# A change to a kernel

A Trainium2 kernel in raw Bass for eight cores. Each change is traced through the code before it is run; then its result is given, and at the end why.

## The inputs

From the reference program:

~~~python
kernel_name = 'mk_prb_d1_jaxref_1024_1ae2ae'
def setup_inputs(seed: int = 0):
    np.random.seed(seed)
    _w = jnp.asarray
    def _L0_attn_setup():
        import jax, jax.numpy as jnp
        import numpy as np
        D_MODEL = 1024
        NUM_HEADS = 16
        D_K = D_MODEL // NUM_HEADS
        key = jax.random.key(seed)
        ks = jax.random.split(key, 9)
        B, S = (2, 2048)
        s = 1.0 / np.sqrt(D_MODEL)
        x = jax.random.normal(ks[0], (B, S, D_MODEL), dtype=jnp.float32)
        wq = jax.random.normal(ks[1], (D_MODEL, D_MODEL), dtype=jnp.float32) * s
        wk = jax.random.normal(ks[2], (D_MODEL, D_MODEL), dtype=jnp.float32) * s
        wv = jax.random.normal(ks[3], (D_MODEL, D_MODEL), dtype=jnp.float32) * s
        wo = jax.random.normal(ks[4], (D_MODEL, D_MODEL), dtype=jnp.float32) * s
        bq = jax.random.normal(ks[5], (D_MODEL,), dtype=jnp.float32) * 0.01
        bk = jax.random.normal(ks[6], (D_MODEL,), dtype=jnp.float32) * 0.01
        bv = jax.random.normal(ks[7], (D_MODEL,), dtype=jnp.float32) * 0.01
        bo = jax.random.normal(ks[8], (D_MODEL,), dtype=jnp.float32) * 0.01
        return {'x': x, 'wq': wq, 'bq': bq, 'wk': wk, 'bk': bk, 'wv': wv, 'bv': bv, 'wo': wo, 'bo': bo}
    _L0_attn_in = _L0_attn_setup()
    def _L0_ffn_setup():
        import jax, jax.numpy as jnp
        import numpy as np
        CAPACITY_FACTOR = 0.5
        key = jax.random.key(seed)
        ks = jax.random.split(key, 5)
        B, S, D, F = (4, 4096, 1024, 4096)
        scale_in = 1.0 / np.sqrt(D)
        scale_ff = 1.0 / np.sqrt(F)
        return {'hidden_states': jax.random.normal(ks[0], (B, S, D), dtype=jnp.float32), 'w_router': jax.random.normal(ks[1], (D,), dtype=jnp.float32) * scale_in, 'W1': jax.random.normal(ks[2], (D, F), dtype=jnp.float32) * scale_in, 'b1': jnp.zeros((F,), dtype=jnp.float32), 'W2': jax.random.normal(ks[3], (F, D), dtype=jnp.float32) * scale_ff, 'b2': jnp.zeros((D,), dtype=jnp.float32)}
    _L0_ffn_in = _L0_ffn_setup()
    _d = {
        "L0_attn_x": _L0_attn_in["x"],
        "L0_attn_wq": _L0_attn_in["wq"],
        "L0_attn_bq": _L0_attn_in["bq"],
        "L0_attn_wk": _L0_attn_in["wk"],
        "L0_attn_bk": _L0_attn_in["bk"],
        "L0_attn_wv": _L0_attn_in["wv"],
        "L0_attn_bv": _L0_attn_in["bv"],
        "L0_attn_wo": _L0_attn_in["wo"],
        "L0_attn_bo": _L0_attn_in["bo"],
        "L0_ffn_w_router": _L0_ffn_in["w_router"],
        "L0_ffn_W1": _L0_ffn_in["W1"],
        "L0_ffn_b1": _L0_ffn_in["b1"],
        "L0_ffn_W2": _L0_ffn_in["W2"],
        "L0_ffn_b2": _L0_ffn_in["b2"],
    }
    _x0 = _d["L0_attn_x"]
    _d["L0_attn_x"] = jax.random.normal(jax.random.fold_in(jax.random.key(seed), 1), (32, 2048, 1024), dtype=_x0.dtype)
    del _x0
    return _d
~~~

## The kernel

This version passes the check below. Parts that the changes do not touch are left out, as marked.

~~~python
import contextlib
import numpy as np
import ml_dtypes
import concourse.bass as bass
from concourse.bass import IndirectOffsetOnAxis as IOA
import concourse.mybir as mybir
from concourse.bass_utils import run_bass_kernel_spmd
F32 = mybir.dt.float32
BF16 = mybir.dt.bfloat16
U32 = mybir.dt.uint32
AF = mybir.ActivationFunctionType
ALU = mybir.AluOpType
# ... lines 13 to 18 left out
    def up(self, event=None, n=1):
        self.count += n
        if event is not None:
            self.values[self.name, event] = self.count
        return self.handle, n
    def at(self, event):
        if self.counting:
            return self.handle, 1
        return self.handle, self.values[self.name, event]
    def name_now(self, event):
        self.values[self.name, event] = self.count
    def now(self):
        return self.handle, self.count
PAIRS = 8
CHUNKS = 4
STEPS = 8
ROWSTEPS = PAIRS * CHUNKS * STEPS
W1SLOTS = 8
# ... lines 37 to 43 stand in the diff
    units = [("xt", r, t) for t in range(8)]
# ... lines 45 to 49 left out
def out_projection(r, tiles):
    tiles = list(tiles)
    units = [("ot", r, tiles[0])]
    for i, mt in enumerate(tiles):
        if i + 1 < len(tiles):
# ... lines 55 to 68 stand in the diff
        self.R = R
# ... lines 70 to 76 stand in the diff
        for u in self.after:
            self.step[u] = self.N
        self.order = self.before + [u for f in self.fill for u in f] + self.after
# ... lines 80 to 91 stand in the diff
            return self.step[("fl", r, unit[2], 0)] + 1
# ... lines 93 to 106 stand in the diff
        credit = 0.0
        for l in range(ROWSTEPS):
# ... lines 109 to 112 left out
            while True:
# ... lines 114 to 122 left out
                elif able:
                    queue = stream
                else:
# ... lines 126 to 132 stand in the diff
                self.step[unit] = g
# ... lines 134 to 137 left out
        self.turn = {}
        self.turns = []
# ... lines 140 to 147 left out
        self.token_tiles = [u for u in self.order if u[0] in ("ot", "gt", "xt")]
        self.token_index = {u: n for n, u in enumerate(self.token_tiles)}
# ... lines 150 to 156 stand in the diff
        pool = [[] for _ in range(N + 1)]
        vec = [[] for _ in range(N + 1)]
        act = [[] for _ in range(N + 1)]
        def put(plan, s, *task):
            plan[min(max(s, 0), N)].append(task)
        for n, u in enumerate(self.token_tiles):
            if n < 16:
# ... lines 164 to 172 stand in the diff
            for ch in range(2):
                for f in range(32):
                    i = (2 * r + ch) * 32 + f
                    s = step[self.f1_unit(i - W1SLOTS)] if i >= W1SLOTS else 16 + 2 * i
                    if ch == 0 and f < W1SLOTS and r > 0:
                        s = step[("o", r - 1, 15, 1)]
# ... lines 179 to 185 stand in the diff
            if n >= WQSLOTS:
# ... lines 187 to 198 stand in the diff
                    put(sp, a - 4, "x", r + 1, t)
# ... lines 200 to 241 stand in the diff
    def f2_unit(self, i):
        return ("f2", i // 16, i // 8 % 2, i % 8, 3)
    def wq_units(self, n):
        return (("q", "k", "v")[n % 3], n // 24, n // 3 % 8, 3)
def build_program(S, D, F, R):
    values = {}
    plan = Plan(R)
    _write_program(S, D, F, R, plan, values, True)
    return _write_program(S, D, F, R, plan, values, False)
def _write_program(S, D, F, R, plan, values, counting):
    ST = S // 128
    DT = D // 128
    FT = F // 128
    SEL = S // 2
    NMS = SEL // 128
    N = plan.N
    nc = bass.Bass("TRN2", target_bir_lowering=False)
    est = contextlib.ExitStack()
    def din(name, shape, dt=F32):
        return nc.dram_tensor(name, shape, dt, kind="ExternalInput").ap()
    def scratch(name, shape, dt):
        return nc.dram_tensor(name, shape, dt, kind="Internal").ap()
    x_hbm = din("x", [R, S, D])
    out_hbm = nc.dram_tensor("out", [R, S, D], F32, kind="ExternalOutput").ap()
    wqkv_h = din("wqkv", [24, 128, D])
# ... lines 267 to 279 left out
    wqkvd = scratch("wqkvd", [24, 128, D], BF16)
# ... lines 281 to 283 left out
    xnd = [scratch(f"xnd{k}", [S, D], BF16) for k in range(2)]
    od = scratch("od", [2, S, D], BF16)
    scd = scratch("scd", [1, S], F32)
    combd = scratch("combd", [S, 2], F32)
    out_rows = out_hbm.rearrange("r s d -> (r s) d")
    def signal(name):
        return Signal(est.enter_context(nc.semaphore(name)), name, values, counting)
    def signals(name, n):
        return [signal(f"{name}{k}") for k in range(n)]
    CONST, LATE = signal("CONST"), signal("LATE")
# ... lines 294 to 308 stand in the diff
    bq_sb, bk_sb, b1_sb = sb("bq_sb", [128, DT]), sb("bk_sb", [128, DT]), sb("b1_sb", [128, FT])
    hb1 = sb("hb1", [128, FT])
    b2_sb, wr_sb = sb("b2_sb", [128, D]), sb("wr_sb", [128, D])
    id_sb = sb("id_sb", [128, 128], BF16)
    lt_sb = sb("lt_sb", [128, 128])
# ... lines 314 to 318 left out
    nm, nmr, r1p = sb("nm", [128, ST]), sb("nmr", [128, ST]), sb("r1p", [128, ST])
    r_sb, dots = sb("r_sb", [128, ST]), sb("dots", [128, ST])
    sc = sb("sc", [128, 2, ST])
    gth = sb("gth", [128, ST])
    rka, rkb, rkc = sb("rka", [128, ST]), sb("rkb", [128, ST]), sb("rkc", [128, ST])
    rk_u = sb("rk_u", [128, ST], U32)
    comb_sb = sb("comb_sb", [128, ST, 2])
# ... lines 326 to 328 left out
    wq_sb = sb("wq_sb", [128, WQSLOTS, DT, 128], BF16)
    xn_T = sb("xn_T", [128, DT, S], BF16)
    q_sb, k_sb = sb("q_sb", [128, 2, S], BF16), sb("k_sb", [128, 2, S], BF16)
# ... lines 332 to 344 stand in the diff
        bo_sb = es.enter_context(nc.sbuf_tensor("bo_sb", [128, D], F32))
        oT = es.enter_context(nc.sbuf_tensor("oT", [128, 2, DT, 128], BF16))
        ost = es.enter_context(nc.sbuf_tensor("ost", [128, 2, D], F32))
        sB = es.enter_context(nc.sbuf_tensor("sB", [128, S], F32))
        junk = es.enter_context(nc.sbuf_tensor("junk", [128, S], BF16))
    h_sb = sb("h_sb", [128, FT, 512], BF16)
    y_sb = sb("y_sb", [128, 4, D])
    w2_sb = sb("w2_sb", [128, 2, FT, 128], BF16)
    ps_s = [est.enter_context(nc.psum_tensor(f"ps_s{k}", [128, 1024], F32)) for k in range(2)]
    ps_v = est.enter_context(nc.psum_tensor("ps_v", [128, 2, 512], F32))
    with contextlib.ExitStack() as es:
        ps_t = [es.enter_context(nc.psum_tensor(f"ps_t{k}", [128, DT, 128], BF16)) for k in range(2)]
    ps_f = [est.enter_context(nc.psum_tensor(f"ps_f{k}", [128, 512], F32)) for k in range(2)]
    def step_of(g):
        return g // ROWSTEPS, g // 32 % PAIRS, g // STEPS % CHUNKS, g % STEPS
    def x_tile(r, t):
        return x0[:, t, :] if r == 0 else xst[:, t % 2, :]
# ... lines 362 to 375 stand in the diff
            return ACT.at(("out of bank", turn))
# ... lines 377 to 384 stand in the diff
            if i >= 2:
                eng.wait_ge(*VEC.at(("out of bank", plan.turn[plan.wq_units(3 * i - 4)])))
            eng.dma_start(out=bv_sb[:, i % 2, :], in_=bv_h[i % PAIRS]).then_inc(*BVL[i % 2].up(i, 16))
        def task(t):
            kind = t[0]
            if kind == "tok":
                n = t[1]
# ... lines 392 to 398 stand in the diff
                    src = xnd[u[1] % 2]
                eng.dma_start(out=tok[:, n % TOKSLOTS, :], in_=src[u[2] * 128:(u[2] + 1) * 128, :]).then_inc(*TOK[n % TOKSLOTS].up(n, 16))
            elif kind == "w1":
                i = t[1]
# ... lines 403 to 409 stand in the diff
            elif kind == "w2":
                i = t[1]
# ... lines 412 to 418 stand in the diff
                load_wq(t[1])
# ... lines 420 to 437 left out
            elif kind == "xnst":
                r, k = t[1], t[2]
                eng.wait_ge(*VEC.at(("xn", r, k)))
                if k == 0 and r > 1:
                    eng.wait_ge(*FILL.at(("gt", r - 2, NMS - 1)))
                eng.dma_start(out=xnd[r % 2][k * 128:(k + 1) * 128, :], in_=xnb[:, k % 2, :]).then_inc(*XNST[k % 2].up((r, k), 16))
                XNST[k % 2].name_now(("row", r))
            elif kind == "basest":
# ... lines 446 to 452 stand in the diff
            elif kind == "ostage":
                b = t[1]
                r, p, c, _ = step_of(b * STEPS)
                eng.wait_ge(*VEC.at(("norm", b)))
                if r > 1 and p == 0 and c < 2:
                    eng.wait_ge(*FILL.at(("ot", r - 2, ST - 1)))
# ... lines 459 to 473 stand in the diff
            elif kind == "combld":
                r = t[1]
                eng.wait_ge(*COMBW.at(r))
# ... lines 477 to 480 left out
        eng.dma_start(out=id_sb[:, :], in_=id_h).then_inc(*CONST.up("all", 16))
        for t in range(ST):
            eng.dma_start(out=x0[:, t, :], in_=x_hbm[0, t * 128:(t + 1) * 128, :]).then_inc(*X0[t].up((0, t), 16))
            if t == 4:
# ... lines 485 to 500 stand in the diff
        for sem in BASEST:
# ... lines 502 to 510 stand in the diff
            k = done[0]
            done[0] += 1
            if k >= 2:
                eng.wait_ge(*CONV[k % 2].now())
            eng.dma_start(out=out, in_=in_).then_inc(*CONV[k % 2].up(name, 16))
        def power(r, t):
            eng.wait_ge(*VEC.at(("var", r, t)))
            eng.tensor_tensor(r0[:, t:t + 1], ve[:, t:t + 1], half[:, 0:1], ALU.pow).then_inc(*POOL.up(("pow", r, t)))
        def task(t):
# ... lines 520 to 522 left out
            elif kind == "base":
# ... lines 524 to 527 left out
                eng.tensor_scalar(x_tile(r, k), x_tile(r, k), r1p[:, k:k + 1], nmr[:, k:k + 1], ALU.mult, ALU.add).then_inc(*POOL.up(("base", r, k)))
            elif kind == "gather":
                n = t[1]
# ... lines 531 to 538 stand in the diff
            elif kind == "scatter":
                r, m = t[1], t[2]
                eng.wait_ge(*VEC.at(("gated", r, m)))
                if m == 0:
                    for sem in (() if r == 0 else BASEST):
                        eng.wait_ge(*sem.at(("row", r)))
                eng.indirect_dma_start(
                    out=out_rows, out_offset=IOA(idxu[:, r % 2, m:m + 1], 0), in_=y_sb[:, m % 4, :], in_offset=None,
                    compute_op=ALU.add, element_offset=r * S * D).then_inc(*SCAT[m % 4].up((r, m // 4), 16))
# ... lines 548 to 564 stand in the diff
            elif kind == "cvwq":
                convert(("wq", t[1]), wqkvd[t[1]], wqkv_h[t[1]])
            elif kind == "cvw2":
# ... lines 568 to 584 stand in the diff
        def unit(u):
# ... lines 586 to 591 left out
            if kind in ("q", "k"):
                _, r, p, n = u
# ... lines 594 to 600 stand in the diff
                _, r, p, n = u
# ... lines 602 to 608 stand in the diff
                        mm = eng.matmul(bank[:, i * 128:(i + 1) * 128], xn_T[:, k, kt * 128:(kt + 1) * 128], wq_sb[:, w % WQSLOTS, k, :], start=(k == 0), stop=(k == DT - 1))
            elif kind in ("xt", "ot", "gt"):
# ... lines 611 to 639 stand in the diff
        def score(g):
# ... lines 641 to 671 left out
        for g in range(N):
            if g + 1 < N:
                score(g + 1)
            for u in plan.fill[g]:
                unit(u)
# ... lines 677 to 682 stand in the diff
                eng.activation(attn[:, g % 2, i].rearrange("p a q -> p (a q)"), ps_s[i][:, :], AF.Exp, scale=0.125)._wait_ge(*SCORE.at((g, i))).then_inc(*ACT.up(("exp", g, i)))
# ... lines 684 to 698 left out
        def unit(u):
            if u[0] == "f1":
                gelu(u[1], u[2], u[3])
            elif u[0] == "fl":
                gelu(u[1], u[2], 32 + 2 * u[3])
# ... lines 704 to 714 stand in the diff
        exps(0)
        for g in range(N):
            if g + 1 < N:
                exps(g + 1)
            for u in plan.fill[g]:
# ... lines 720 to 725 stand in the diff
        ACT.name_now(("xnT", 0, t))
    def vector_program(eng):
        def v(inst, event=None):
            if VEC.count:
                inst._wait_ge(*VEC.now())
            inst.then_inc(*VEC.up(event))
# ... lines 732 to 749 left out
            v(eng.tensor_scalar(r1p[:, c], r_sb[:, c], 1.0, None, ALU.add), ("r1p", r, t))
        def dot(r, t):
            c = slice(t, t + 1)
            v(eng.scalar_tensor_tensor(xnb[:, t % 2, :], x_tile(r, t), nm[:, c], wr_sb[:, :], ALU.add, ALU.mult, accum_out=dots[:, c]), ("dot", r, t))
# ... lines 754 to 782 stand in the diff
        def gated(r, m):
            v(eng.tensor_single_scalar(y_sb[:, m % 4, :], y_sb[:, m % 4, :], comb2[:, r % 2, m, 1:2], ALU.mult), ("gated", r, m))
        def hidden(r, ch, f):
            i = f % RING
# ... lines 787 to 793 stand in the diff
            v(eng.scalar_tensor_tensor(h_sb[:, f, :], gs[:, i, :], 1.0, gy[:, i, :], ALU.add, ALU.mult), ("h", r, ch, f))
# ... lines 795 to 798 left out
        def gelu(r, ch, slot, u=None):
            if slot >= 4:
                hidden(r, ch, slot - 4)
# ... lines 802 to 811 stand in the diff
                gelu(u[1], u[2], u[3], u)
# ... lines 813 to 841 left out
            elif kind == "ot":
# ... lines 843 to 854 stand in the diff
                _, r, ch, s, _ = u
                if s == 0 and r + ch > 0:
                    for sem in SCAT:
# ... lines 858 to 866 left out
            v(eng.tensor_tensor(ostg[:, b % 2].rearrange("p q (h c) -> p h q c", h=2), pv[:, :, :, 0:64], rec[:, :, :].unsqueeze(3).to_broadcast([128, 2, 4, 64]), ALU.mult), ("norm", b))
        def task(t):
# ... lines 869 to 873 left out
            elif kind == "dot0":
# ... lines 875 to 887 stand in the diff
            while units and units[0][0] != "xt":
# ... lines 889 to 909 left out
                task(t)
# ... lines 911 to 916 stand in the diff
# ... lines 917 to 922 left out
def _host_layouts(inputs, n_cores):
# ... lines 924 to 926 left out
    D, F = W1.shape
    DT, FT = D // 128, F // 128
    S = x.shape[1]
# ... lines 930 to 949 left out
    B = x.shape[0]
    R = B // n_cores
    return [dict(com, x=np.ascontiguousarray(x[c * R:(c + 1) * R]))
            for c in range(n_cores)]
def kernel(**inputs):
    x = inputs["L0_attn_x"]
    B, S, D = x.shape
    F = inputs["L0_ffn_W1"].shape[1]
# ... lines 958 to 962 left out
~~~

## The check

Each version is built for the chip and then run in the instruction-level simulator with its race detector on. The run must end, and the outputs must be finite and agree with the reference within bounds. A version can fail by a data race, a semaphore race, a deadlock, NaN or inf, wrong values, a read of memory that it has not written, or a refusal by the build. The simulator fills memory that was never written with NaN and refuses most reads of bytes that still belong to an earlier tile. The race detector takes semaphore waits and drains, with what follows from them, as order. Queue order serves between TensorE's matmuls and transposes, except in the row-tile case below; on another engine it does not order a compute instruction's write after an earlier compute instruction's read, whatever the distance. It also counts as data races, when nothing orders them, two engines on one PSUM bank and 32-partition quadrant, reads included; two matmuls from different row tiles of one tiling mode into one bank and quadrant; and two Pool instructions in which different Q7 cores both read or both write the same 16 partitions, the cores being counted from each operand's start partition. A wait on an engine's compute instruction covers its earlier compute instructions. Most reads of SBUF or PSUM bytes last written under another tensor's name are refused, padding included.

## Change 1, to the kernel above

~~~diff
--- before.py
+++ after.py
@@ -37,7 +37,7 @@
 TOKSLOTS = 3
 WQSLOTS = 4
 RING = 4
-COST = {"q": 8, "k": 8, "v": 8, "o": 8, "f1": 8, "f2": 8, "ot": 2, "gt": 2, "xt": 2, "fl": 0}
+COST = {"q": 8, "k": 8, "v": 8, "o": 8, "f1": 8, "f2": 8, "ot": 2, "gt": 2, "xt": 2, "fl": 0, "p7": 1, "o7": 1}
 def row_projections(r, p):
     return [(w, r, p, n) for w in ("q", "k", "v") for n in range(4)]
 def first_projections(r):
@@ -55,14 +55,20 @@
             units.append(("ot", r, tiles[i + 1]))
         units += [("o", r, mt, 0), ("o", r, mt, 1)]
     return units
-def feed_forward(r):
-    units = [("gt", r, m) for m in range(4)]
+def feed_forward(r, ahead):
+    head = ahead[-4:]
+    units = ahead[:-4]
+    for m in range(4):
+        units += head[m:m + 1] + [("gt", r, m)]
     for ch in range(2):
         units += [("f1", r, ch, f) for f in range(32)]
         units += [("fl", r, ch, 0), ("fl", r, ch, 1)]
         if ch == 0:
-            units += [("gt", r, m) for m in range(4, 8)]
-        units += [("f2", r, ch, s, i) for s in range(8) for i in range(4)]
+            units += [("gt", r, m) for m in range(4, 7)]
+        for s in range(8):
+            units += [("f2", r, ch, s, i) for i in range(4)]
+            if ch == 0 and s == 0:
+                units.append(("gt", r, 7))
     return units
 class Plan:
     def __init__(self, R):
@@ -70,7 +76,7 @@
         self.N = R * ROWSTEPS
         self.fill = [[] for _ in range(self.N + 1)]
         self.before = [u for u in first_projections(0)]
-        self.after = out_projection(R - 1, range(12, 16))
+        self.after = [("p7", R - 1, 3)]
         self.step = {u: -1 for u in self.before}
         for r in range(R):
             self.place_row(r)
@@ -80,12 +86,13 @@
         self.banks()
         self.loads()
     def first_ffn(self, r):
-        return r * ROWSTEPS + (37 if r == 0 else 46)
+        return r * ROWSTEPS + (36 if r == 0 else 44)
     def ready(self, unit):
         kind, r = unit[0], unit[1]
         if kind in ("ot", "o"):
-            c = unit[2] // 4
-            return r * ROWSTEPS + 224 + 8 * (c + 1) + 3
+            return self.rows_stored(r, unit[2]) + 3
+        if kind == "p7":
+            return r * ROWSTEPS + 224 + 8 * (unit[2] + 1) + 1
         if kind == "gt":
             return self.first_ffn(r) if unit[2] < 4 else 0
         if kind == "fl" and unit[3] == 1:
@@ -93,14 +100,19 @@
         if kind == "f2":
             return self.step[("f1", r, unit[2], 31)] + 2
         return 0
+    def rows_stored(self, r, mt):
+        if r == self.R - 1 and mt >= 8:
+            return r * ROWSTEPS + 192 + 8 * (mt // 4 + 1)
+        return r * ROWSTEPS + 224 + 8 * (mt // 4 + 1)
     def place_row(self, r):
         stream = []
         if r > 0:
             stream += out_projection(r - 1, range(16))
-        stream += feed_forward(r)
+        stream = feed_forward(r, stream)
         if r == self.R - 1:
-            for c in range(3):
-                stream += out_projection(r, range(4 * c, 4 * c + 4))
+            stream += out_projection(r, [12, 13, 14, 15, 8, 9, 10, 11])
+            stream += out_projection(r, range(8))
+            stream += [("p7", r, 2)] + [("o7", r, mt, n) for mt in range(8, 12) for n in range(2)]
         quota = [row_projections(r, p + 1) for p in range(PAIRS - 1)]
         quota.append(first_projections(r + 1) if r + 1 < self.R else [])
         left = sum(COST[u[0]] for part in [stream, *quota] for u in part)
@@ -126,7 +138,7 @@
                     credit = min(credit, 4.0)
                     break
                 cost = COST[queue[0][0]]
-                if cost > 0 and credit < cost / 2 and not (queue is part and l % 32 >= 28):
+                if cost > 0 and credit < cost / 2 and not (queue is part and l % 32 >= 28) and l < ROWSTEPS - 1:
                     break
                 unit = queue.pop(0)
                 self.fill[g].append(unit)
@@ -150,7 +162,7 @@
     def ln_step(self, r, t):
         return (r - 1) * ROWSTEPS + 16 + 12 * t
     def rank_step(self, r, t):
-        return r * ROWSTEPS + (13 + t if r == 0 else 4 + 2 * t)
+        return r * ROWSTEPS + (12 + t if r == 0 else 4 + 2 * t)
     def loads(self):
         N, R, step = self.N, self.R, self.step
         sp = [[] for _ in range(N + 1)]
@@ -164,9 +176,9 @@
                 continue
             s = step[self.token_tiles[n - TOKSLOTS]]
             if u[0] == "ot":
-                put(sp, max(s, u[1] * ROWSTEPS + 224 + 8 * (u[2] // 4 + 1) + 1), "tok", n)
+                put(sp, max(s, self.rows_stored(u[1], u[2]) + 1), "tok", n)
             elif u[0] == "xt":
-                put(sp, max(s, self.ln_step(u[1], u[2]) + 4), "tok", n)
+                put(sp, max(s, self.ln_step(u[1], u[2]) + 5), "tok", n)
             else:
                 put(pool, max(s, self.rank_step(u[1], 15) + 6), "gather", n)
         for r in range(R):
@@ -179,7 +191,7 @@
                     put(sp, s, "w1", i)
                 for s8 in range(8):
                     i = (2 * r + ch) * 8 + s8
-                    s = step[self.f2_unit(i - 2)] if i >= 2 else 70 + i
+                    s = step[self.f2_unit(i - 2)] if i >= 2 else 78 + i
                     put(sp, s, "w2", i)
             put(sp, step[("f1", r, 1, 31)], "wo", r)
         for n in range(R * PAIRS * 3):
@@ -187,12 +199,14 @@
                 put(sp, step[self.wq_units(n - WQSLOTS)], "wq", n)
             if n % 3 == 2 and n >= 6:
                 put(sp, step[self.wq_units(n - 6)], "bv", n // 3)
-        for g in range(0, N, STEPS):
+        for g in range(0, N - 2 * STEPS, STEPS):
             put(sp, g + STEPS, "ostage", g // STEPS)
         for r in range(R):
             put(sp, step[("f2", r, 1, 7, 3)], "bo", r)
             for mt in range(16):
                 put(pool, step[("o", r, mt, 1)] + 1, "oadd", r, mt)
+                if r == R - 1 and 8 <= mt < 12:
+                    put(pool, step[("o7", r, mt, 1)] + 1, "oadd7", r, mt)
             if r + 1 < R:
                 for t in range(16):
                     a = self.ln_step(r + 1, t)
@@ -200,42 +214,47 @@
                     put(vec, a, "stats", r + 1, t)
                     put(pool, a, "pow", r + 1, t)
                     put(vec, a + 1, "norm", r + 1, t)
-                    put(pool, a + 2, "base", r + 1, t)
-                    put(sp, a + 2, "xnst", r + 1, t)
-                    put(sp, a + 3, "basest", r + 1, t)
-                put(act, self.ln_step(r + 1, 15) + 2, "gate", r + 1)
+                    put(vec, a + 2, "xn", r + 1, t)
+                    put(pool, a + 3, "base", r + 1, t)
+                    put(sp, a + 3, "xnst", r + 1, t)
+                    put(sp, a + 4, "basest", r + 1, t)
+                a = self.ln_step(r + 1, 15)
+                put(act, a + 3, "gate", r + 1)
+                put(vec, a + 3, "turn", r + 1)
+                put(sp, a + 4, "scst", r + 1)
             k0 = self.rank_step(r, 0)
-            put(sp, k0 - 3, "scst", r)
-            put(sp, k0 - 2, "scld", r)
+            put(sp, k0 - (2 if r == 0 else 4), "scld", r)
             for t in range(16):
                 put(vec, self.rank_step(r, t), "rank", r, t)
+                put(pool, self.rank_step(r, t), "comb", r, t)
             k1 = self.rank_step(r, 15)
-            put(vec, k1 + 1, "place", r)
-            put(pool, k1 + 1, "comb", r)
-            put(sp, k1 + 4, "combld", r)
+            put(sp, k1 + 2, "combld", r)
             put(vec, k1 + 5, "index", r)
             for ch in range(2):
                 g = step[("f2", r, ch, 7, 3)]
                 for i in range(4):
-                    put(vec, g + 1, "gated", r, 4 * ch + i)
-                    put(pool, g + 2, "scatter", r, 4 * ch + i)
+                    put(vec, g + 1 + i // 2, "gated", r, 4 * ch + i)
+                    put(pool, g + 2 + i // 2, "scatter", r, 4 * ch + i)
         for t in range(16):
             put(vec, t // 2, "dot0", t)
             put(pool, t // 2 + 1, "base", 0, t)
             put(sp, t // 2 + 2, "basest", 0, t)
         put(act, 9, "gate", 0)
+        put(vec, 8, "turn", 0)
+        put(sp, 9, "scst", 0)
         for k in range(16):
             put(pool, 1 + 3 * k, "cvw1", k)
         for n in range(6, 24):
             put(pool, step[self.wq_units(n - WQSLOTS)] - 10, "cvwq", n)
+        for n in range(4):
+            put(pool, 140 + 4 * n, "cvwq", n)
         for s8 in range(8):
             put(pool, 50 + 6 * s8, "cvw2", s8)
         put(pool, 150, "cvwo", 0)
-        rank = {"pow": 0, "gather": 1, "scatter": 2, "oadd": 2, "comb": 3, "cvw1": 4, "cvwq": 4, "cvw2": 4, "cvwo": 4, "base": 5,
+        rank = {"pow": 0, "gather": 1, "scatter": 1, "oadd": 2, "oadd7": 3, "comb": 3, "cvw1": 4, "cvwq": 4, "cvw2": 4, "cvwo": 4, "base": 5,
                 "tok": 0, "w1": 1, "w2": 1, "wq": 1, "bv": 1, "wo": 1, "bo": 1, "x": 2, "ostage": 3, "scst": 2, "scld": 2, "combld": 2, "xnst": 4, "basest": 4}
         for tasks in sp + pool:
             tasks.sort(key=lambda t: rank[t[0]])
-        sp[N].sort(key=lambda t: t[0] == "tok")
         self.sp, self.pool, self.vec, self.act = sp, pool, vec, act
     def f1_unit(self, i):
         return ("f1", i // 64, i // 32 % 2, i % 32)
@@ -294,15 +313,15 @@
     CONV = signals("CONV", 2)
     X0 = signals("X0", 16)
     XLD, BASEST, XNST = signals("XLD", 2), signals("BASEST", 2), signals("XNST", 2)
-    BASE0, XN0 = signal("BASE0"), signals("XN0", TOKSLOTS)
+    BASE0, XN0 = signals("BASE0", 2), signal("XN0")
     TOK, GATH = signals("TOK", TOKSLOTS), signals("GATH", TOKSLOTS)
-    WQL, BVL = signals("WQL", WQSLOTS), signals("BVL", 2)
+    WQ0, WQL, BVL = signals("WQ0", WQSLOTS), signals("WQL", WQSLOTS), signals("BVL", 2)
     W1L, W2L = signals("W1L", W1SLOTS), signals("W2L", 2)
     WOL, BOL = signal("WOL"), signal("BOL")
     OSTG = signals("OSTG", 2)
-    OADD, SCAT = signals("OADD", 2), signals("SCAT", 4)
+    OADD, OADD7, SCAT = signals("OADD", 2), signal("OADD7"), signals("SCAT", 4)
     SCST, SCLD, COMBW, COMBR = signal("SCST"), signal("SCLD"), signal("COMBW"), signal("COMBR")
-    FILL, SCORE, VALUE = signal("FILL"), signal("SCORE"), signal("VALUE")
+    FILL, SCORE, VALUE, END = signal("FILL"), signal("SCORE"), signal("VALUE"), signal("END")
     ACT, VEC, POOL = signal("ACT"), signal("VEC"), signal("POOL")
     def sb(name, shape, dt=F32):
         return est.enter_context(nc.sbuf_tensor(name, shape, dt))
@@ -332,13 +351,17 @@
     v_sb = sb("v_sb", [128, 2, ST, 2, 66], BF16)
     attn = sb("attn", [128, 2, 2, 2, 512], BF16)
     ostg = sb("ostg", [128, 2, 4, 128], BF16)
+    with nc.sbuf_tensor("xn0", [128, ST, D], BF16) as xn0:
+        pass
     w1_sb = sb("w1_sb", [128, W1SLOTS, DT, 128], BF16)
     wo_sb = w1_sb[:, :, :, :].rearrange("p k a b -> p k (a b)")
+    gy, gs = sb("gy", [128, RING, 512]), sb("gs", [128, RING, 512])
     xst = sb("xst", [128, 2, D])
+    with nc.sbuf_tensor("s16", [2 * ST, 128], F32) as s16:
+        pass
     xnb = sb("xnb", [128, 2, D], BF16)
     tok = sb("tok", [128, TOKSLOTS, D], BF16)
     xng_T = sb("xng_T", [128, DT, 512], BF16)
-    gy, gs = sb("gy", [128, RING, 512]), sb("gs", [128, RING, 512])
     with nc.sbuf_tensor("x0", [128, ST, D], F32) as x0:
         pass
     with contextlib.ExitStack() as es:
@@ -362,14 +385,24 @@
     def landed_x(r, t):
         return X0[t].at((r, t)) if r == 0 else XLD[t % 2].at((r, t))
     def stored_base(r, t):
-        return BASE0.at("all") if r == 0 else BASEST[t % 2].at((r, t))
+        return BASE0[t // 8].at("all") if r == 0 else BASEST[t % 2].at((r, t))
     def wq_index(r, p, w):
         return (r * PAIRS + p) * 3 + w
-    conversions = [("wq", n) for n in range(6)]
+    conversions = [("wq", n) for n in range(4, 6)]
     for tasks in plan.pool:
         conversions += [(t[0][2:], t[1]) for t in tasks if t[0] in ("cvw1", "cvwq", "cvw2", "cvwo")]
     def converted(kind, n):
         return CONV[conversions.index((kind, n)) % 2].at((kind, n))
+    def end_bank(q):
+        if q < 2:
+            return [ps_s[q][:, 0:512], ps_s[q][:, 512:1024]]
+        if q == 2:
+            return [ps_v[:, 0, :], ps_v[:, 1, :]]
+        return [ps_f[(len(plan.turns) + n) % 2][:, :] for n in range(2)]
+    def end_tile(q):
+        return (gy, gs)[q % 2][:, q // 2 * 2:q // 2 * 2 + 2, :].rearrange("p a c -> p (a c)")
+    def weights_there(w):
+        return WQ0[w].at(w) if w < WQSLOTS else WQL[w % WQSLOTS].at(w)
     def emptied(turn):
         u = plan.turns[turn]
         if u[0] == "xt" and u[1] == 0:
@@ -377,8 +410,7 @@
         return VEC.at(("out of bank", turn))
     def sync_program(eng):
         def load_wq(n):
-            if n >= WQSLOTS:
-                eng.wait_ge(*FILL.at(plan.wq_units(n - WQSLOTS)))
+            eng.wait_ge(*FILL.at(plan.wq_units(n - WQSLOTS)))
             eng.wait_ge(*converted("wq", n % 24))
             eng.dma_start(out=wq_sb[:, n % WQSLOTS].rearrange("p k m -> p (k m)"), in_=wqkvd[n % 24]).then_inc(*WQL[n % WQSLOTS].up(n, 16))
         def load_bv(i):
@@ -392,7 +424,7 @@
                 u = plan.token_tiles[n]
                 eng.wait_ge(*FILL.at(plan.token_tiles[n - TOKSLOTS]))
                 if u[0] == "ot":
-                    eng.wait_ge(*OSTG[u[2] // 4 % 2].at((u[1] * PAIRS + 7) * CHUNKS + u[2] // 4))
+                    eng.wait_ge(*OSTG[u[2] // 4 % 2].at(plan.rows_stored(u[1], u[2]) // STEPS - 1))
                     src = od[u[1] % 2]
                 else:
                     eng.wait_ge(*XNST[u[2] % 2].at((u[1], u[2])))
@@ -403,7 +435,9 @@
                 f = i % 32
                 if i >= W1SLOTS:
                     eng.wait_ge(*FILL.at(plan.f1_unit(i - W1SLOTS)))
-                if i % 64 < W1SLOTS and i >= 64:
+                if i < W1SLOTS:
+                    eng.wait_ge(*XN0.at("all"))
+                elif i % 64 < W1SLOTS:
                     eng.wait_ge(*FILL.at(("o", i // 64 - 1, 15, 1)))
                 eng.wait_ge(*converted("w1", f // 2))
                 eng.dma_start(out=w1_sb[:, i % W1SLOTS].rearrange("p k m -> p (k m)"), in_=w1d[f]).then_inc(*W1L[i % W1SLOTS].up(i, 16))
@@ -412,7 +446,7 @@
                 if i >= 2:
                     eng.wait_ge(*FILL.at(plan.f2_unit(i - 2)))
                 else:
-                    eng.wait_ge(*BASE0.at("all"))
+                    eng.wait_ge(*BASE0[1].at("all"))
                 eng.wait_ge(*converted("w2", i % 8))
                 eng.dma_start(out=w2_sb[:, i % 2].rearrange("p f c -> p (f c)"), in_=w2d[i % 8]).then_inc(*W2L[i % 2].up(i, 16))
             elif kind == "wq":
@@ -446,7 +480,7 @@
                 r, k = t[1], t[2]
                 eng.wait_ge(*POOL.at(("base", r, k)))
                 if r == 0:
-                    eng.dma_start(out=out_hbm[r, k * 128:(k + 1) * 128, :], in_=x0[:, k, :]).then_inc(*BASE0.up("all", 16))
+                    eng.dma_start(out=out_hbm[r, k * 128:(k + 1) * 128, :], in_=x0[:, k, :]).then_inc(*BASE0[k // 8].up("all", 16))
                 else:
                     eng.dma_start(out=out_hbm[r, k * 128:(k + 1) * 128, :], in_=xst[:, k % 2, :]).then_inc(*BASEST[k % 2].up((r, k), 16))
                     BASEST[k % 2].name_now(("row", r))
@@ -459,15 +493,15 @@
                 eng.dma_start(out=od[r % 2, c * 512:(c + 1) * 512, p * 128:(p + 1) * 128].rearrange("(q p) d -> p q d", p=128), in_=ostg[:, b % 2]).then_inc(*OSTG[b % 2].up(b, 16))
             elif kind == "scst":
                 r = t[1]
-                eng.wait_ge(*VEC.at(("score", r)))
+                eng.wait_ge(*VEC.at(("turned", r)))
                 if r > 0:
                     eng.wait_ge(*SCLD.at(r - 1))
-                eng.dma_start(out=scd[0].rearrange("(t p) -> p t", p=128), in_=sc[:, r % 2, :], allow_slow_non_contiguous=True).then_inc(*SCST.up(r, 16))
+                eng.dma_start(out=scd[0].rearrange("(t p) -> t p", p=128), in_=s16[r % 2 * ST:(r % 2 + 1) * ST, :]).then_inc(*SCST.up(r, 16))
             elif kind == "scld":
                 r = t[1]
                 eng.wait_ge(*SCST.at(r))
                 if r == 0:
-                    eng.wait_ge(*BASE0.at("all"))
+                    eng.wait_ge(*BASE0[0].at("all"))
                 else:
                     eng.wait_ge(*FILL.at(("f2", r - 1, 1, 7, 3)))
                 eng.dma_start(out=sB[:, :], in_=scd[0].partition_broadcast(128)).then_inc(*SCLD.up(r, 16))
@@ -485,16 +519,13 @@
                 for dst, src in ((bq_sb, bq_h), (bk_sb, bk_h), (b1_sb, b1_h)):
                     eng.dma_start(out=dst[:, :], in_=src).then_inc(*CONST.up("all", 16))
                 load_bv(0)
-        for n in range(WQSLOTS):
-            load_wq(n)
         for dst, src in ((wr_sb, wr_h), (b2_sb, b2_h), (lt_sb, lt_h)):
             eng.dma_start(out=dst[:, :], in_=src).then_inc(*LATE.up("all", 16))
         eng.dma_start(out=comb_sb[:, :, 0:1], in_=tok_h.unsqueeze(2), allow_slow_non_contiguous=True).then_inc(*LATE.up("all", 16))
         load_bv(1)
         for t in range(ST):
             eng.wait_ge(*ACT.at(("xn0", t)))
-            eng.dma_start(out=xnd[0][t * 128:(t + 1) * 128, :], in_=tok[:, t % TOKSLOTS, :]).then_inc(*XN0[t % TOKSLOTS].up(t, 16))
-            XN0[t % TOKSLOTS].name_now(("row", 0))
+            eng.dma_start(out=xnd[0][t * 128:(t + 1) * 128, :], in_=xn0[:, t, :]).then_inc(*XN0.up("all", 16))
         for g in range(N + 1):
             for t in plan.sp[g]:
                 task(t)
@@ -502,9 +533,11 @@
             eng.wait_ge(*sem.at(("row", R - 1)))
         for sem in SCAT:
             eng.wait_ge(*sem.at((R - 1, 1)))
-        for mt in (ST - 2, ST - 1):
+        for mt in (6, 7):
             eng.wait_ge(*OADD[mt % 2].at((R - 1, mt)))
-        eng.wait_ge(*BASE0.at("all"))
+        eng.wait_ge(*OADD7.at("all"))
+        for sem in BASE0:
+            eng.wait_ge(*sem.at("all"))
     def pool_program(eng):
         done = [0]
         def convert(name, out, in_):
@@ -531,8 +564,11 @@
                 _, r, m = plan.token_tiles[n]
                 eng.wait_ge(*VEC.at(("index", r)))
                 eng.wait_ge(*FILL.at(plan.token_tiles[n - TOKSLOTS]))
-                for sem in (XN0 if r == 0 else XNST):
-                    eng.wait_ge(*sem.at(("row", r)))
+                if r == 0:
+                    eng.wait_ge(*XN0.at("all"))
+                else:
+                    for sem in XNST:
+                        eng.wait_ge(*sem.at(("row", r)))
                 eng.indirect_dma_start(
                     out=tok[:, n % TOKSLOTS, :], out_offset=None, in_=xnd[r % 2],
                     in_offset=IOA(idxu[:, r % 2, m:m + 1], 0)).then_inc(*GATH[n % TOKSLOTS].up(n, 16))
@@ -548,17 +584,21 @@
             elif kind == "oadd":
                 r, mt = t[1], t[2]
                 eng.wait_ge(*VEC.at(("ost", r, mt, 1)))
-                if mt == 0:
+                if mt == 0 or r == R - 1:
                     for sem in SCAT:
                         eng.wait_ge(*sem.at((r, 1)))
                 eng.dma_start(out=out_hbm[r, mt * 128:(mt + 1) * 128, :], in_=ost[:, mt % 2, :], accum_op=ALU.add).then_inc(*OADD[mt % 2].up((r, mt), 16))
+            elif kind == "oadd7":
+                r, mt = t[1], t[2]
+                eng.wait_ge(*VEC.at(("last part", r, mt, 1)))
+                eng.wait_ge(*OADD[mt % 2].at((r, mt)))
+                eng.dma_start(out=out_hbm[r, mt * 128:(mt + 1) * 128, :], in_=y_sb[:, mt % 4, :], accum_op=ALU.add).then_inc(*OADD7.up("all", 16))
             elif kind == "comb":
-                r = t[1]
-                eng.wait_ge(*VEC.at(("comb", r)))
-                if r > 0:
+                r, k = t[1], t[2]
+                eng.wait_ge(*VEC.at(("rank", r, k)))
+                if r > 0 and k == 0:
                     eng.wait_ge(*COMBR.at(r - 1))
-                for k in range(ST):
-                    eng.indirect_dma_start(out=combd, out_offset=IOA(rk_u[:, k:k + 1], 0), in_=comb_sb[:, k, :], in_offset=None).then_inc(*COMBW.up(r, 16))
+                eng.indirect_dma_start(out=combd, out_offset=IOA(rk_u[:, k:k + 1], 0), in_=comb_sb[:, k, :], in_offset=None).then_inc(*COMBW.up(r, 16))
             elif kind == "cvw1":
                 k = t[1]
                 convert(("w1", k), w1d[2 * k:2 * k + 2].rearrange("f p m -> (f p) m"), w1_h[2 * k:2 * k + 2].rearrange("f p m -> (f p) m"))
@@ -568,17 +608,24 @@
                 convert(("w2", t[1]), w2d[t[1]], w2_h[t[1]])
             elif kind == "cvwo":
                 convert(("wo", 0), wod, wo_h)
-        for n in range(3):
-            convert(("wq", n), wqkvd[n], wqkv_h[n])
+        for n in range(WQSLOTS):
+            eng.dma_start(out=wq_sb[:, n].rearrange("p k m -> p (k m)"), in_=wqkv_h[n]).then_inc(*WQ0[n].up(n, 16))
         for t in range(ST):
             power(0, t)
-            if t in (4, 6, 8):
-                n = 3 + (t - 4) // 2
+            if t in (8, 10):
+                n = 4 + (t - 8) // 2
                 convert(("wq", n), wqkvd[n], wqkv_h[n])
         for g in range(N + 1):
             for t in plan.pool[g]:
                 task(t)
+        for q in range(4):
+            mt = 12 + q
+            eng.wait_ge(*(VEC if q % 2 == 0 else ACT).at(("end", q)))
+            eng.wait_ge(*OADD[mt % 2].at((R - 1, mt)))
+            eng.dma_start(out=out_hbm[R - 1, mt * 128:(mt + 1) * 128, :], in_=end_tile(q), accum_op=ALU.add).then_inc(*OADD7.up("all", 16))
     def tensor_program(eng):
+        def heads_of(u):
+            return DT - 1 if u[1] == R - 1 and u[2] >= 8 else DT
         def bank_free(u):
             if plan.turn[u] >= 2:
                 eng.wait_ge(*emptied(plan.turn[u] - 2))
@@ -594,7 +641,8 @@
                 w = wq_index(r, p, 0 if kind == "q" else 1)
                 if p == 0:
                     eng.wait_ge(*(ACT if r == 0 else VEC).at(("xnT", r, 4 * n + 3)))
-                eng.wait_ge(*WQL[w % WQSLOTS].at(w))
+                if n == 0:
+                    eng.wait_ge(*weights_there(w))
                 for k in range(DT):
                     mm = eng.matmul(bank[:, :], wq_sb[:, w % WQSLOTS, k, :], xn_T[:, k, n * 512:(n + 1) * 512], start=(k == 0), stop=(k == DT - 1))
             elif kind == "v":
@@ -602,7 +650,8 @@
                 w = wq_index(r, p, 2)
                 if p == 0:
                     eng.wait_ge(*(ACT if r == 0 else VEC).at(("xnT", r, 4 * n + 3)))
-                eng.wait_ge(*WQL[w % WQSLOTS].at(w))
+                if n == 0:
+                    eng.wait_ge(*weights_there(w))
                 for i in range(4):
                     kt = 4 * n + i
                     for k in range(DT):
@@ -611,29 +660,48 @@
                 n = plan.token_index[u]
                 if n < 16:
                     eng.wait_ge(*ACT.at(("xn0", n)))
+                    src = xn0[:, n, :]
                 else:
                     eng.wait_ge(*(GATH if kind == "gt" else TOK)[n % TOKSLOTS].at(n))
+                    src = tok[:, n % TOKSLOTS, :]
                 tb = ps_t[plan.turn[u] % 2]
-                for k in range(DT):
-                    mm = eng.transpose(tb[:, k, :], tok[:, n % TOKSLOTS, k * 128:(k + 1) * 128], id_sb[:, :])
+                for k in range(heads_of(u) if kind == "ot" else DT):
+                    mm = eng.transpose(tb[:, k, :], src[:, k * 128:(k + 1) * 128], id_sb[:, :])
+            elif kind == "p7":
+                _, r, c = u
+                b = (r * PAIRS + PAIRS - 1) * CHUNKS + c
+                eng.wait_ge(*VEC.at(("norm", b)))
+                tb = ps_t[plan.turn[u] % 2]
+                for q in range(4):
+                    mm = eng.transpose(tb[:, q, :], ostg[:, b % 2, q, :], id_sb[:, :])
+            elif kind == "o7":
+                _, r, mt, n = u
+                if mt % 4 == 0 and n == 0:
+                    eng.wait_ge(*VEC.at(("oT7", r, mt // 4)))
+                mm = eng.matmul(bank[:, :], oT[:, mt // 4 % 2, mt % 4, :], wo_sb[:, DT - 1, n * 512:(n + 1) * 512], start=True, stop=True)
             elif kind == "o":
                 _, r, mt, n = u
-                eng.wait_ge(*WOL.at(r))
-                eng.wait_ge(*VEC.at(("oT", r, mt)))
-                for k in range(DT):
-                    mm = eng.matmul(bank[:, :], oT[:, mt % 2, k, :], wo_sb[:, k, n * 512:(n + 1) * 512], start=(k == 0), stop=(k == DT - 1))
+                if n == 0:
+                    eng.wait_ge(*WOL.at(r))
+                    eng.wait_ge(*VEC.at(("oT", r, mt)))
+                heads = heads_of(u)
+                for k in range(heads):
+                    mm = eng.matmul(bank[:, :], oT[:, mt % 2, k, :], wo_sb[:, k, n * 512:(n + 1) * 512], start=(k == 0), stop=(k == heads - 1))
             elif kind == "f1":
                 _, r, ch, f = u
                 i = (2 * r + ch) * 32 + f
-                eng.wait_ge(*VEC.at(("xngT", r, 4 * ch + 3)))
+                if f == 0:
+                    eng.wait_ge(*VEC.at(("xngT", r, 4 * ch + 3)))
                 eng.wait_ge(*W1L[i % W1SLOTS].at(i))
                 for k in range(DT):
                     mm = eng.matmul(bank[:, :], w1_sb[:, i % W1SLOTS, k, :], xng_T[:, k, :], start=(k == 0), stop=(k == DT - 1))
             else:
                 _, r, ch, s, i = u
                 n = (2 * r + ch) * 8 + s
-                eng.wait_ge(*VEC.at(("h", r, ch, 31)))
-                eng.wait_ge(*W2L[n % 2].at(n))
+                if s == 0 and i == 0:
+                    eng.wait_ge(*VEC.at(("h", r, ch, 31)))
+                if i == 0:
+                    eng.wait_ge(*W2L[n % 2].at(n))
                 for f in range(FT):
                     mm = eng.matmul(bank[:, i * 128:(i + 1) * 128], h_sb[:, f, i * 128:(i + 1) * 128], w2_sb[:, n % 2, f, :], start=(f == 0), stop=(f == FT - 1))
             mm.then_inc(*FILL.up(u))
@@ -677,6 +745,13 @@
             value(g)
         for u in plan.after:
             unit(u)
+        eng.wait_ge(*VEC.at(("oT7", R - 1, 3)))
+        for q in range(4):
+            for n in range(2):
+                if q == 3:
+                    eng.wait_ge(*emptied(len(plan.turns) - 2 + n))
+                mm = eng.matmul(end_bank(q)[n], oT[:, 1, q, :], wo_sb[:, DT - 1, n * 512:(n + 1) * 512], start=True, stop=True)
+            mm.then_inc(*END.up(q))
     def scalar_program(eng):
         def exps(g):
             for i in range(2):
@@ -704,11 +779,8 @@
                 gelu(u[1], u[2], 33 + 2 * u[3])
         eng.wait_ge(*CONST.at("all"))
         for t in range(ST):
-            if t >= TOKSLOTS:
-                eng.wait_ge(*FILL.at(("xt", 0, t - TOKSLOTS)))
-                eng.wait_ge(*XN0[t % TOKSLOTS].at(t - TOKSLOTS))
             eng.wait_ge(*X0[t].at((0, t)))
-            eng.activation(tok[:, t % TOKSLOTS, :], x0[:, t, :], AF.Identity, bias=nmr[:, t:t + 1], scale=r_sb[:, t:t + 1])._wait_ge(*VEC.at(("r1p", 0, t))).then_inc(*ACT.up(("xn0", t)))
+            eng.activation(xn0[:, t, :], x0[:, t, :], AF.Identity, bias=nmr[:, t:t + 1], scale=r_sb[:, t:t + 1])._wait_ge(*VEC.at(("r1p", 0, t))).then_inc(*ACT.up(("xn0", t)))
             if t > 0:
                 empty0(eng, t - 1)
         empty0(eng, ST - 1)
@@ -720,6 +792,10 @@
                 unit(u)
             for kind, r in plan.act[g]:
                 eng.activation(gth[:, :], sc[:, r % 2, :], AF.Tanh, scale=0.5)._wait_ge(*VEC.at(("score", r))).then_inc(*ACT.up(("gate", r)))
+        eng.activation(end_tile(1), ps_s[1][:, :], AF.Identity)._wait_ge(*END.at(1)).then_inc(*ACT.up(("end", 1)))
+        eng.wait_ge(*END.at(3))
+        for n in range(2):
+            eng.activation(end_tile(3)[:, n * 512:(n + 1) * 512], end_bank(3)[n], AF.Identity).then_inc(*ACT.up(("end", 3)))
     def empty0(eng, t):
         turn = plan.turn["xt", 0, t]
         eng.activation(xn_T[:, :, t * 128:(t + 1) * 128], ps_t[turn % 2][:, :, :], AF.Identity)._wait_ge(*FILL.at(("xt", 0, t))).then_inc(*ACT.up(("out of bank", turn)))
@@ -754,29 +830,35 @@
             v(eng.tensor_mul(sc[:, r % 2, c], dots[:, c], r_sb[:, c]), ("score", r))
         def norm_rows(r, t):
             scale(r, t)
+            if t == 0 and r > 1:
+                eng.wait_ge(*SCST.at(r - 1))
             if t >= 2:
                 eng.wait_ge(*XNST[t % 2].at((r, t - 2)))
             elif r > 1:
                 eng.wait_ge(*XNST[t % 2].at((r - 1, ST - 2 + t)))
             dot(r, t)
+        def normed(r, t):
             v(eng.tensor_scalar(xnb[:, t % 2, :], x_tile(r, t), r_sb[:, t:t + 1], nmr[:, t:t + 1], ALU.mult, ALU.add), ("xn", r, t))
             VEC.name_now(("dot", r, t))
+        def turn_scores(r):
+            if r > 0:
+                eng.wait_ge(*XNST[0].at((r, ST - 2)))
+            for b in range(4):
+                v(eng.transpose(s16[:, 32 * b:32 * b + 32], sc[32 * b:32 * b + 32, :, :].rearrange("p a t -> p (a t)")), ("turned", r))
         def rank(r, t):
             own = sc[:, r % 2, t:t + 1]
+            c = slice(t, t + 1)
             if t == 0:
+                eng.wait_ge(*ACT.at(("gate", r)))
+                if r > 0:
+                    eng.wait_ge(*COMBW.at(r - 1))
+                v(eng.tensor_scalar(comb_sb[:, :, 1:2], gth[:, :].unsqueeze(2), 0.5, 0.5, ALU.mult, ALU.add))
                 eng.wait_ge(*SCLD.at(r))
             else:
-                v(eng.tensor_scalar(junk[:, 0:128 * t], sB[:, 0:128 * t], own, 0.0, ALU.is_ge, ALU.add, accum_out=rka[:, t:t + 1]))
-            v(eng.tensor_scalar(junk[:, 128 * t:S], sB[:, 128 * t:S], own, 0.0, ALU.is_gt, ALU.add, accum_out=rkb[:, t:t + 1]))
-            v(eng.scalar_tensor_tensor(junk[:, 0:128], sB[:, 128 * t:128 * t + 128], own, lt_sb[:, :], ALU.is_equal, ALU.mult, accum_out=rkc[:, t:t + 1]), ("rank", r, t))
-        def place(r):
-            v(eng.tensor_add(rkc[:, :], rkc[:, :], rkb[:, :]))
-            v(eng.tensor_add(rkc[:, 1:ST], rkc[:, 1:ST], rka[:, 1:ST]))
-            if r > 0:
-                eng.wait_ge(*COMBW.at(r - 1))
-            v(eng.tensor_copy(rk_u[:, :], rkc[:, :]))
-            eng.wait_ge(*ACT.at(("gate", r)))
-            v(eng.tensor_scalar(comb_sb[:, :, 1:2], gth[:, :].unsqueeze(2), 0.5, 0.5, ALU.mult, ALU.add), ("comb", r))
+                v(eng.tensor_scalar(junk[:, 0:128 * t], sB[:, 0:128 * t], own, 0.0, ALU.is_ge, ALU.add, accum_out=rka[:, c]))
+            v(eng.tensor_scalar(junk[:, 128 * t:S], sB[:, 128 * t:S], own, 0.0, ALU.is_gt, ALU.add, accum_out=rkb[:, c]))
+            v(eng.scalar_tensor_tensor(junk[:, 0:128], sB[:, 128 * t:128 * t + 128], own, lt_sb[:, :], ALU.is_equal, ALU.mult, accum_out=rkc[:, c]))
+            v(eng.scalar_tensor_tensor(rk_u[:, c], rka[:, c], rkb[:, c], rkc[:, c], ALU.add, ALU.add), ("rank", r, t))
         def index(r):
             eng.wait_ge(*COMBR.at(r))
             v(eng.tensor_copy(idxu[:, r % 2, :], comb2[:, r % 2, :, 0:1].rearrange("p k c -> p (k c)")), ("index", r))
@@ -787,7 +869,8 @@
             eng.wait_ge(*ACT.at(("tanh", r, ch, f)))
             if ch == 0 and f == 0:
                 if r == 0:
-                    eng.wait_ge(*BASE0.at("all"))
+                    for sem in BASE0:
+                        eng.wait_ge(*sem.at("all"))
                 else:
                     for mt in (ST - 2, ST - 1):
                         eng.wait_ge(*OADD[mt % 2].at((r - 1, mt)))
@@ -802,10 +885,14 @@
             if u is not None:
                 turn = plan.turn[u]
                 eng.wait_ge(*FILL.at(u))
+                if r == 0 and ch == 0 and slot == 0:
+                    eng.wait_ge(*XN0.at("all"))
                 v(eng.tensor_scalar(gy[:, slot % RING, :], ps_f[turn % 2][:, :], 0.5, hb1[:, slot:slot + 1], ALU.mult, ALU.add), ("y", r, ch, slot))
                 VEC.name_now(("out of bank", turn))
             if 2 <= slot <= 33:
                 inner(r, ch, slot - 2)
+        def tiles_o(r):
+            return [u[2] for u in plan.order if u[0] == "ot" and u[1] == r]
         def unit(u):
             kind = u[0]
             if kind == "f1":
@@ -843,12 +930,24 @@
                 _, r, mt = u
                 v(eng.tensor_copy(oT[:, mt % 2], ps_t[turn % 2][:, :, :]), out)
                 VEC.name_now(("oT", r, mt))
+            elif kind == "p7":
+                _, r, c = u
+                v(eng.tensor_copy(oT[:, c % 2, 0:4], ps_t[turn % 2][:, 0:4, :]), out)
+                VEC.name_now(("oT7", r, c))
+            elif kind == "o7":
+                _, r, mt, n = u
+                if mt % 4 == 0 and n == 0:
+                    for sem in SCAT:
+                        eng.wait_ge(*sem.at((r, 1)))
+                v(eng.tensor_copy(y_sb[:, mt % 4, n * 512:(n + 1) * 512], bank[:, :]), out)
+                VEC.name_now(("last part", r, mt, n))
             elif kind == "o":
                 _, r, mt, n = u
-                if mt == 0 and n == 0:
+                if n == 0:
                     eng.wait_ge(*BOL.at(r))
-                if n == 0 and mt >= 2:
-                    eng.wait_ge(*OADD[mt % 2].at((r, mt - 2)))
+                    i = tiles_o(r).index(mt)
+                    if i >= 2:
+                        eng.wait_ge(*OADD[mt % 2].at((r, tiles_o(r)[i - 2])))
                 v(eng.tensor_add(ost[:, mt % 2, n * 512:(n + 1) * 512], bank[:, :], bo_sb[:, n * 512:(n + 1) * 512]), out)
                 VEC.name_now(("ost", r, mt, n))
             else:
@@ -875,13 +974,17 @@
                 dot(0, t[1])
             elif kind == "rank":
                 rank(t[1], t[2])
-            elif kind == "place":
-                place(t[1])
+            elif kind == "xn":
+                normed(t[1], t[2])
+            elif kind == "turn":
+                turn_scores(t[1])
             elif kind == "index":
                 index(t[1])
             elif kind == "gated":
                 gated(t[1], t[2])
         v(eng.memset(half[:, :], -0.5))
+        v(eng.memset(sc[:, :, :], 0.0))
+        v(eng.memset(rka[:, :], 0.0))
         v(eng.memset(v_sb[:, :, :, :, 64:65], 1.0), "ones")
         units = list(plan.before)
         def projections0():
@@ -911,6 +1014,10 @@
         divide(N // STEPS - 1)
         for u in plan.after:
             unit(u)
+        eng.wait_ge(*END.at(0))
+        v(eng.tensor_copy(end_tile(0), ps_s[0][:, :]), ("end", 0))
+        eng.wait_ge(*END.at(2))
+        v(eng.tensor_copy(end_tile(2), ps_v[:, :, :].rearrange("p a c -> p (a c)")), ("end", 2))
     with nc.Block() as blk:
         blk.sync(sync_program)
         blk.gpsimd(pool_program)
~~~

### Trace

1. The hunks in order.
 - Plan: adds units p7 and o7. The stream merges the last four out-projection units with gt. The last row projects tiles 12-15 and 8-11 before 0-7. `first_ffn`, `rank_step` and the task steps shift.
 - Loads: the last two `ostage` blocks are dropped, "oadd7", "turn" and "xn" are added, and "comb" runs per tile.
 - Semaphores: BASE0 is split in two, XN0 becomes one, and WQ0, OADD7 and END are new.
 - SBUF: `xn0` lies over w1_sb, gy and gs; `s16` lies over xnb.
 - Sync and Pool: new waits, direct casting loads of wq 0-3, and a tail of four accumulating DMAs.
 - PE: waits are thinned to the first unit of a group. `heads_of` gives seven transposes or matmuls for late tiles of the last row. p7, o7 and the end matmuls are added.
 - ACT and VEC: xn0 writes, end evacuations, `turn_scores`, a per-tile rank, and oT7/o7 evacuation.

2. Overlay of xn0. Its size is 16*1024*2 = 32768 B. w1_sb is 16384 B, gy 8192 B and gs 8192 B, so the sum is exactly 32768 and xst is untouched. Can w1 slot 0 be loaded while PE still transposes xn0 tile 0? The load waits `XN0.at("all")`, whose sixteenth DMA waits ACT xn0(15). On ACT that follows empty0(13), which waited FILL xt(0,13). Slots 0-7 are tiles 0-7, so they are covered. gy and gs (tiles 8-15) are written after `FILL.at(u)` of the first f1, behind every xt on PE, with XN0 also waited. Closed.

3. Overlay of s16. It takes 512 B at the start of xnb slot 0, on partitions 0-31. `norm_rows` waits SCST only for `r > 1`; does dot(1,0) overwrite s16 while the row-0 store reads it? rank(0,0) sits on VEC at step 12 and waits `SCLD.at(0)`; that load was issued after `SCST.at(0)`. dot(1,0) comes at step 17, after it on VEC. For r > 0, `turn_scores` waits XNST[0] of tile 14, the last reader of xnb slot 0. The four 32x32 transposes read 32 columns, all set by the memset of `sc`. Closed.

4. BASE0 halves over x0 (4096 B per tile). sB is at 16384-24575, which is tiles 4-5; junk is tile 6; BASE0[0] covers tiles 0-7. w2_sb is at 49152-65535, tiles 12-15, under BASE0[1]. h_sb takes tiles 0-7 and y_sb tiles 8-11; the first `hidden` waits both halves. Each half counts 8*16 = 128 and is waited at its total. Closed.

5. Rank. `rka[:, 0:1]` is never written at t = 0, but the new memset of rka supplies 0.0. rk_u column k is written before "comb" k waits ("rank", r, k). Reuse for the next row waits COMBW(r-1) at t = 0. The gate is waited before comb_sb is written. Closed.

6. Last-row stores. For mt 8-15, `rows_stored` gives 192 + 8(c+1). For c = 3 this is 224, block index r*32 + 27 = (r*8+6)*4 + 3, pair 6. So od holds seven pairs of the current row and column block 7 holds older data. PE accordingly transposes `range(heads_of(u))`, seven blocks, and multiplies seven heads. The eighth head comes through p7 and o7, or the end matmuls, from ostg slots 0 (c=2) and 1 (c=3), which nothing overwrites afterwards. The arithmetic is complete.

7. What does VEC read for those seven-block tiles? The evacuation of "ot" is unchanged: `v(eng.tensor_copy(oT[:, mt % 2], ps_t[turn % 2][:, :, :]), out)`. It reads all eight blocks, 8*128*2 = 2048 B per partition. PE wrote 7*128*2 = 1792 B. Who last wrote bytes 1792-2047?
 - `ps_t` is allocated inside an ExitStack that closes, then `ps_f` is allocated. PSUM has eight banks by the Trainium skill's PSUM page; ps_s takes four, ps_v two, and ps_f reuses the two banks of ps_t.
 - Turns alternate banks. The last row's tail begins ot12, ot13, o12/0, o12/1, ot14. The units before ot12 are f2, or q/k/v of pair projections; all write `ps_f` in [128,512] fp32, filling 2048 B.
 - Hence for ot12 the last writer of bytes 1792-2047 is a `ps_f` matmul, and ot12 leaves them so.
 Is there any seven-block tile where an earlier full ps_t write survives in those bytes? Between it and the last full ot/gt in either bank lie many ps_f units, such as the 32 f2 units of chunk 1. None survives for the first tile.

8. Does something make that read legal? `heads_of` is defined inside `tensor_program` only; `vector_program` has no slice for "ot". By contrast the new p7 evacuation reads `ps_t[turn % 2][:, 0:4, :]`, exactly what PE wrote. The stale eighth block would go to oT[:, mt%2, 7], which `for k in range(heads)` with seven heads never uses, so values would not be hurt. The check nevertheless refuses most reads of bytes last written under another tensor's name. The read occurs for mt = 12 on every schedule.

9. o7 and y_sb. o7 writes y_sb slots 0-3 after SCAT(r,1) is waited for all four semaphores, so the scatter reads are finished. "oadd7" waits the OADD of the same rows. oT slot 0 is rewritten after FILL p7, behind all earlier "o" matmuls on PE. Closed.

10. End tail. ps_s[0] and ps_s[1] are rewritten after PE's last value step, which needed ACT's exps. ps_v is rewritten after oT7, which follows the last norm. The ps_f banks wait `emptied(len-2+n)`. Each evacuation waits its END value while PE is in other banks. gy and gs are idle by then. The tail DMAs wait OADD of tiles 12-15, and sync waits the OADD7 total of 8*16 = 128. Closed.

11. OADD order. `tiles_o` is 12-15, 8-11, 0-7; entry i-2 has the parity of entry i, and the final waits on 6 and 7 match the last of each parity. Closed.

12. Weighing. The overlays and the tail close by named waits. The fault met first, and on every schedule, is the full-bank VEC copy of a seven-block transpose in the last row: bytes 1792-2047 belong to ps_f's last write. The run is expected to stop with that refused read.

Verdict before the run: it reads memory that it has not written, or goes out of bounds (chance of passing: 9 in 100).

### Result

The version read memory that it had not written, or went out of bounds.

~~~text
RuntimeError: Attempt to read data for psum tensor ps_t0 (id: 4) accessed memory that's potentially conflicting with
  - ps_f0 (line 380, 
~~~

## Trying a fix

Steps 7 and 8 found it. The read is of `ps_t0` (id 4), the bank VEC empties for "ot"; `ps_f0` is the conflicting tensor, and line 380 stands in its entry, where the message is cut. VEC's copy must stop at `heads_of(u)` blocks, the bound PE uses.

~~~diff
--- before.py
+++ after.py
@@ -402,4 +402,6 @@
     def end_tile(q):
         return (gy, gs)[q % 2][:, q // 2 * 2:q // 2 * 2 + 2, :].rearrange("p a c -> p (a c)")
+    def heads_of(u):
+        return DT - 1 if u[1] == R - 1 and u[2] >= 8 else DT
     def weights_there(w):
         return WQ0[w].at(w) if w < WQSLOTS else WQL[w % WQSLOTS].at(w)
@@ -625,6 +627,4 @@
             eng.dma_start(out=out_hbm[R - 1, mt * 128:(mt + 1) * 128, :], in_=end_tile(q), accum_op=ALU.add).then_inc(*OADD7.up("all", 16))
     def tensor_program(eng):
-        def heads_of(u):
-            return DT - 1 if u[1] == R - 1 and u[2] >= 8 else DT
         def bank_free(u):
             if plan.turn[u] >= 2:
@@ -929,5 +929,5 @@
             elif kind == "ot":
                 _, r, mt = u
-                v(eng.tensor_copy(oT[:, mt % 2], ps_t[turn % 2][:, :, :]), out)
+                v(eng.tensor_copy(oT[:, mt % 2, 0:heads_of(u)], ps_t[turn % 2][:, 0:heads_of(u), :]), out)
                 VEC.name_now(("oT", r, mt))
             elif kind == "p7":
~~~

PE and VEC now share one `heads_of`, so a late tile of the last row is written and read over the same seven blocks. The seven-head matmuls never read block 7 of `oT`, and p7 fills blocks 0 to 3 before they are used. No count or allocation changes. The remaining risk is a second fault in the new tail or the left-out lines, which the early stop hid. Chance of passing: 77 in 100.

The patched version passed the check.

The pass confirms that the simulator refuses no read of bytes last written under another tensor's name and that the new tail and overlays hold in the simulator; the patched version was not run on a chip. The patch cures the fault: for the late tiles of the last row VEC's program now copies seven blocks instead of also reading a block that the transposes of that tile did not write. It adds no wait and gives up no part of the change. The copy for "p7" already matched its four transposes, so no other place needs mending.

## Why change 1 failed

The deciding rule is the checker's, as the check states it: most reads of SBUF or PSUM bytes last written under another tensor's name are refused. The banks of ps_t are reused by ps_f, so a block that PE skips still belongs to ps_f where a ps_f matmul wrote it last.

Only the checker objects: the stale block lands in oT block 7, and `for k in range(heads)` with `heads` at seven never reads it. The kernel before change 1 wrote all eight blocks by `for k in range(DT)`, which made VEC's full copy legal.

The trace in hindsight. The forecast before the run of change 1 was right. Steps 7 and 8 decided it: 1792 B written, 2048 B read, the block unused afterwards.

Step 7 is false in "all write `ps_f` in [128,512] fp32, filling 2048 B": an f2 unit writes `bank[:, i * 128:(i + 1) * 128]`, 128 columns or 512 B; only four units sharing one bank fill 2048 B. Its bank alternation rests on left-out turn lines, and so does step 8's claim that tile 12 is refused on every schedule. The message fits but names no tile.

Step 6 is loose in "seven heads" and "The eighth head": each such block is one pair, 128 columns or two heads of 64. The same holds for "seven-head matmuls" in the text of the fix. The patched version's pass closes the overlay, rank and tail doubts for the simulator only.

To carry over. When a change shortens the writes into memory that two tensor names share, check that every read through one name covers only bytes last written under that name, even where the extra bytes are never used.
